# Early reload of the attention numerators into the V buffer, with the reciprocal step and the gate's load waits rearranged

A Trainium2 kernel in raw Bass, reviewed for correctness before it was run.

## The reference

~~~python
import numpy as np
import jax
import jax.numpy as jnp
def _softmax(x, axis=-1):
    return jax.nn.softmax(x, axis=axis)
def _gelu(x):
    return jax.nn.gelu(x, approximate=True)
def _silu(x):
    return jax.nn.silu(x)
def _sigmoid(x):
    return jax.nn.sigmoid(x)
def _layernorm(x, axis=-1, eps=1e-05):
    m = jnp.mean(x, axis=axis, keepdims=True)
    v = jnp.var(x, axis=axis, keepdims=True)
    return (x - m) / jnp.sqrt(v + eps)
def _scatter_add(tgt, idx, src, axis=0):
    return tgt.at[idx].add(src)
def _segment_sum(src, seg, n):
    return jax.ops.segment_sum(src, seg, n)
kernel_name = 'mk_seq_preln_d1_jaxref_r8_e08e81'
def setup_inputs(seed: int=0):
    np.random.seed(seed)
    _w = jnp.asarray
    def _L0_attn_setup():
        import jax, jax.numpy as jnp
        import numpy as np
        B, S, D = (2, 256, 128)
        H = 16
        K = 21
        HD = D // H
        def _tisa_bias(amplitudes, sharpness, offsets, seq_len):
            rel = jnp.arange(-(seq_len - 1), seq_len, dtype=jnp.float32)
            d = rel[None, None, :] - offsets[:, :, None]
            scores = amplitudes[:, :, None] * jnp.exp(-jnp.abs(sharpness)[:, :, None] * d * d)
            scores = scores.sum(axis=1)
            idx = jnp.arange(seq_len)
            rel_idx = idx[None, :] - idx[:, None] + (seq_len - 1)
            return scores[:, rel_idx]
        key = jax.random.key(seed)
        ks = jax.random.split(key, 7)
        x = jax.random.normal(ks[0], (B, S, D), dtype=jnp.float32)
        w_in = jax.random.normal(ks[1], (D, 3 * D), dtype=jnp.float32) * (1.0 / np.sqrt(D))
        w_gate = jax.random.normal(ks[2], (D, 2 * D), dtype=jnp.float32) * (1.0 / np.sqrt(D))
        b_gate = jnp.zeros((2 * D,), dtype=jnp.float32)
        amplitudes = jax.random.normal(ks[3], (H, K), dtype=jnp.float32) * 0.1
        sharpness = jax.random.uniform(ks[4], (H, K), dtype=jnp.float32, minval=0.05, maxval=0.3)
        max_fv, min_fv = (S // 2, 5)
        offsets = jax.random.uniform(ks[5], (H, K), dtype=jnp.float32, minval=-float(max_fv), maxval=float(max_fv))
        return {'x': x, 'w_in': w_in, 'w_gate': w_gate, 'b_gate': b_gate, 'amplitudes': amplitudes, 'sharpness': sharpness, 'offsets': offsets}
    _L0_attn_in = _L0_attn_setup()
    def _L0_ffn_setup():
        import jax, jax.numpy as jnp
        import numpy as np
        FP8_MAX = 448.0
        def quant_fp8(x):
            amax = jnp.max(jnp.abs(x)).astype(jnp.float32)
            scale = jnp.minimum(FP8_MAX / jnp.maximum(amax, 1e-12), FP8_MAX)
            x_fp8 = jnp.clip(x * scale, -FP8_MAX, FP8_MAX).astype(jnp.float8_e4m3fn)
            return (x_fp8, 1.0 / scale)
        key = jax.random.key(seed)
        k1, k2, k3 = jax.random.split(key, 3)
        B, S, IN, OUT = (4, 1024, 128, 128)
        input = jax.random.normal(k1, (B, S, IN), dtype=jnp.float32)
        bound = 1.0 / np.sqrt(IN)
        weight = jax.random.uniform(k2, (OUT, IN), dtype=jnp.float32, minval=-bound, maxval=bound)
        bias = jax.random.uniform(k3, (OUT,), dtype=jnp.float32, minval=-bound, maxval=bound)
        return {'input': input, 'weight': weight, 'bias': bias}
    _L0_ffn_in = _L0_ffn_setup()
    _d = {'L0_attn_x': _L0_attn_in['x'], 'L0_attn_w_in': _L0_attn_in['w_in'], 'L0_attn_w_gate': _L0_attn_in['w_gate'], 'L0_attn_b_gate': _L0_attn_in['b_gate'], 'L0_attn_amplitudes': _L0_attn_in['amplitudes'], 'L0_attn_sharpness': _L0_attn_in['sharpness'], 'L0_attn_offsets': _L0_attn_in['offsets'], 'L0_ffn_weight': _L0_ffn_in['weight'], 'L0_ffn_bias': _L0_ffn_in['bias']}
    _x0 = _d['L0_attn_x']
    _d['L0_attn_x'] = jax.random.normal(jax.random.fold_in(jax.random.key(seed), 1), (4, 1024, 128), dtype=_x0.dtype)
    del _x0
    return _d
def reference(L0_attn_x, L0_attn_w_in, L0_attn_w_gate, L0_attn_b_gate, L0_attn_amplitudes, L0_attn_sharpness, L0_attn_offsets, L0_ffn_weight, L0_ffn_bias):
    def _L0_attn_ref(x, w_in, w_gate, b_gate, amplitudes, sharpness, offsets):
        import jax, jax.numpy as jnp
        import numpy as np
        B, S, D = (2, 256, 128)
        H = 16
        K = 21
        HD = D // H
        def _tisa_bias(amplitudes, sharpness, offsets, seq_len):
            rel = jnp.arange(-(seq_len - 1), seq_len, dtype=jnp.float32)
            d = rel[None, None, :] - offsets[:, :, None]
            scores = amplitudes[:, :, None] * jnp.exp(-jnp.abs(sharpness)[:, :, None] * d * d)
            scores = scores.sum(axis=1)
            idx = jnp.arange(seq_len)
            rel_idx = idx[None, :] - idx[:, None] + (seq_len - 1)
            return scores[:, rel_idx]
        b, s, d = x.shape
        proj = x @ w_in
        k, v, q = jnp.split(proj, 3, axis=-1)
        def heads(t):
            return t.reshape(b, s, H, HD).transpose(0, 2, 1, 3)
        q, k, v = (heads(q), heads(k), heads(v))
        scale = 1.0 / jnp.sqrt(jnp.float32(HD))
        scores = jnp.einsum('bhqd,bhkd->bhqk', q, k) * scale
        scores = scores + _tisa_bias(amplitudes, sharpness, offsets, s)[None]
        weights = jax.nn.softmax(scores, axis=-1)
        attn = jnp.einsum('bhqk,bhkd->bhqd', weights, v)
        out = attn.transpose(0, 2, 1, 3).reshape(b, s, d)
        gated = out @ w_gate + b_gate
        a, g = jnp.split(gated, 2, axis=-1)
        return a * jax.nn.sigmoid(g)
    def _L0_ffn_ref(input, weight, bias):
        import jax, jax.numpy as jnp
        import numpy as np
        FP8_MAX = 448.0
        def quant_fp8(x):
            amax = jnp.max(jnp.abs(x)).astype(jnp.float32)
            scale = jnp.minimum(FP8_MAX / jnp.maximum(amax, 1e-12), FP8_MAX)
            x_fp8 = jnp.clip(x * scale, -FP8_MAX, FP8_MAX).astype(jnp.float8_e4m3fn)
            return (x_fp8, 1.0 / scale)
        prev_shape = input.shape
        x2d = input.reshape(-1, weight.shape[1])
        w_fp8, w_scale = quant_fp8(weight)
        x_fp8, x_scale = quant_fp8(x2d)
        acc = jnp.matmul(x_fp8.astype(jnp.float32), w_fp8.astype(jnp.float32).T)
        out2d = (acc * (x_scale * w_scale) + bias).astype(jnp.bfloat16)
        out = out2d.reshape(*prev_shape[:-1], weight.shape[0]).astype(input.dtype)
        return out
    x = L0_attn_x
    x = x + _L0_attn_ref(_layernorm(x, axis=-1), L0_attn_w_in, L0_attn_w_gate, L0_attn_b_gate, L0_attn_amplitudes, L0_attn_sharpness, L0_attn_offsets)
    x = x + _L0_ffn_ref(_layernorm(x, axis=-1), L0_ffn_weight, L0_ffn_bias)
    return x
_drawn_inputs = setup_inputs
def setup_inputs(seed=0):
    import zlib
    import numpy as np
    out = dict(_drawn_inputs(seed))
    spreads = {'L0_attn_b_gate': (0.0, 0.1)}
    factors = {'L0_attn_amplitudes': 64.0, 'L0_attn_sharpness': 64.0, 'L0_attn_offsets': 64.0}
    for name, (base, spread) in spreads.items():
        noise = np.random.default_rng([zlib.crc32(name.encode()), seed]).standard_normal(out[name].shape)
        drawn = base * np.exp(spread * noise) if base else spread * noise
        out[name] = jnp.asarray(drawn.astype(out[name].dtype))
    for name, factor in factors.items():
        out[name] = (out[name] * factor).astype(out[name].dtype)
    return out
~~~

## The kernel before

This version passed the check below.

Parts that the change does not touch are left out, as marked.

~~~python
from contextlib import ExitStack
import numpy as np
import concourse.bass as bass
from concourse import mybir
F32 = mybir.dt.float32
F16 = mybir.dt.float16
BF16 = mybir.dt.bfloat16
I32 = mybir.dt.int32
ALU = mybir.AluOpType
ACT = mybir.ActivationFunctionType
AX = mybir.AxisListType
B, S, D = 4, 1024, 128
H, KB = 16, 21
HD = D // H
P = 128
NTOK = B * S
NT = NTOK // P
TB = S // P
HALF = 512
PAIRS = H * KB
PG = 3
PP = PAIRS // PG
GN = 2 * S
T128W = 2 * S - P
T64W = 2 * S - 64
NH2 = H // 2
VW = 32
EPS = 1e-5
QSCALE = float(HD) ** -0.5
SAFE = 60.0
FP8_MAX = 448.0
DPG = 3
WARM_START = 26
WARM_GATE = 48
SETS = 4
LAG = 2
DPH = DPG * TB
RECIPROCAL = 5
ROW = 64
def attention_block(nc, io, out):
    with ExitStack() as ctx:
        def sb(name, shape, dt):
            return ctx.enter_context(nc.sbuf_tensor(name, shape, dt))
        def sem(name):
            return ctx.enter_context(nc.semaphore(name))
        def dram(name, shape, dt):
            return nc.dram_tensor(name, shape, dt, kind="Internal").ap()
        q_dram = dram("q_scratch", [2, P, 2, B, HALF], F16)
        k_dram = dram("k_scratch", [2, P, NTOK], F16)
        g_dram = dram("g_scratch", [32, GN], F32)
        gh_dram = dram("gh_scratch", [32, GN], F16)
        gl_dram = dram("gl_scratch", [32, GN], F16)
        m_dram = dram("m_scratch", [H, NTOK], F16)
        o_dram = dram("o_scratch", [B, H, HD, S], F32)
        r_dram = dram("r_scratch", [2, B, S], F32)
        bg_dram = dram("bg_scratch", [3, 2 * D], BF16)
        x_sb = sb("x_sb", [P, NT, D], F32)
        ident = sb("ident", [P, P], F32)
        win = sb("win", [P, 3 * D], F32)
# ... lines 60 to 67 left out
        ident2 = sb("ident2", [P, 64], F16)
        v_all = sb("v_all", [P, NT, D], F32)
        stats = sb("stats", [P, NT, 6], F32)
        mv = sb("mv", [P, NT, 2], F32)
# ... lines 72 to 75 left out
        qb = [sb(f"qb{p}", [P, B * HALF], F16) for p in range(2)]
        kb = [sb(f"kb{p}", [P, NTOK], F16) for p in range(2)]
        t64s = sb("t64s", [P, 2, 2 * S], F16)
        t64 = [t64s[:, p, :] for p in range(2)]
        t128 = [sb(f"t128_{p}", [P, 2 * S], F32) for p in range(2)]
        vst = [sb(f"vst{p}", [P, NT, VW], F32) for p in range(2)]
        pbuf = sb("pbuf", [P, 8, S], F32)
        dc = [sb(f"dc{p}", [P, B * S // P], F32) for p in range(2)]
        rd = sb("rd", [P, S], F32)
        o_sbs = sb("o_sbs", [P, 2, S], F32)
        o_sb = [o_sbs[:, p, :] for p in range(2)]
        big = pbuf[:, :, :].rearrange("p a c -> p (a c)")
        xn = big[:, 0:NTOK].rearrange("p (n d) -> p n d", d=D)
        xT = big[:, NTOK:2 * NTOK]
        split = sb("split", [P, 4, NTOK], F16)
        splitf = split[:, :, :].rearrange("p a c -> p (a c)").bitcast(F32)
        gauss = [t128[0][0:PP, :], t128[1][0:PP, :], o_sbs[0:PP, :, :].rearrange("p a c -> p (a c)")]
        ps = ctx.enter_context(nc.psum_tensor("ps", [P, 8, HALF], F32))
# ... lines 94 to 162 left out
        first_in = sem("first_in")
        vst_in = sem("vst_in")
        groups_done = sem("groups_done")
        o_ready = [sem(f"o_ready{c}") for c in range(2)]
        o_stored = [sem(f"o_stored{p}") for p in range(2)]
        g_row = sem("g_row")
        g_stored = sem("g_stored")
        def tiles(b):
            return slice(b * TB, (b + 1) * TB)
        def cols(b):
            return slice(b * S, (b + 1) * S)
        def back(b):
# ... lines 175 to 183 left out
        def load_qk(eng, h, p, done):
            for c in range(2):
                for rep in range(2):
                    r = ROW * c + 16 * rep
                    eng.dma_start(qb[p][r:r + 16, :],
                                  q_dram.rearrange("a (h d) c b n -> c h a d (b n)", d=HD)[c, h]).then_inc(done, 16)
            for c in range(2):
                for hl in range(2):
                    for rep in range(2):
                        r = ROW * c + 16 * hl + 8 * rep
                        eng.dma_start(kb[p][r:r + 8, :],
                                      k_dram.rearrange("a (h d) n -> h a d n", d=HD)[h, hl]).then_inc(done, 16)
        def store_qk(eng, b, done):
            for ready, part, hl in ((qh_ready, 0, 0), (kh_ready, 2, 0), (ql_ready, 1, 1), (kl_ready, 3, 1)):
                eng.wait_ge(ready, b + 1)
                src = split[:, part, cols(b)]
                if part < 2:
                    eng.dma_start(q_dram[hl, :, :, b, :], src.rearrange("p (c n) -> p c n", n=HALF))\
                       .then_inc(done, 16)
                else:
                    eng.dma_start(k_dram[hl, :, cols(b)], src).then_inc(done, 16)
        def load_maxima(eng, h, p, done):
            for c in range(2):
                eng.dma_start(qb[p][ROW * c + 32:ROW * c + 33, :],
                              m_dram[h, :].rearrange("(o b c n) -> c o b n", o=1, c=2, n=HALF)[c]).then_inc(done, 16)
        LOADS = 17
        QK_LOADS = 12
        LOADS_G = 13
        def copy_v(eng, h, p):
            eng.tensor_copy(vst[p][:, :, 0:HD], v_all[:, :, :].rearrange("p n (h d) -> p h n d", d=HD)[:, h])\
               .then_inc(vst_in, 1)
        x_t = io["x"].rearrange("b (n p) d -> p (b n) d", p=P)
        NEG1_PAIR = float(np.array([-1.0, -1.0], np.float16).view(np.float32)[0])
        fills = [[(zeros[:, :].bitcast(F32), 0.0), (minus_half[:, :], -0.5), (ones_row[:, :], 1.0),
                  (bg_ones[:, :], 1.0)], []]
        for p in range(2):
# ... lines 220 to 224 left out
            fills[p].append((vst[p][:, :, :], 0.0))
            fills[p].append((vst[p][:, :, HD:HD + 1], 1.0))
        fills[1].append((rd[:, :], 1.0))
        FILLS0 = len(fills[0])
        FILLS = FILLS0 + len(fills[1])
        with nc.Block() as block:
            @block.sync
            def _(eng):
                def load_x(b):
                    eng.dma_start(x_sb[:, tiles(b), :], x_t[:, tiles(b), :]).then_inc(x_in[b], 16)
                load_x(0)
                with nc.allow_non_contiguous_dma(reason="336 parameters"):
                    for dst, name in ((off, "offsets"), (shp, "sharpness"), (amp, "amplitudes")):
                        eng.dma_start(dst[:, :], io[name].rearrange("h k -> (h k)")
# ... lines 239 to 266 left out
                for ready, part, dst, rows in ((qh_ready, 0, qb[0], (0, 16)), (ql_ready, 1, qb[0], (8, 24)),
                                               (kh_ready, 2, kb[0], (0, 8)), (kl_ready, 3, kb[0], (16, 24))):
                    eng.wait_ge(ready, B)
                    for c in range(2):
# ... lines 271 to 273 left out
                        for r in rows:
                            eng.dma_start(dst[ROW * c + r:ROW * c + r + HD, :], src).then_inc(first_in, 16)
            @block.gpsimd
            def _(eng):
# ... lines 278 to 324 left out
            def _(eng):
# ... lines 326 to 335 left out
                def turn(b):
                    eng.wait_ge(xnT_ready, b + 1)
                    eng.activation(xT[:, cols(b)], banks(0, 2), ACT.Copy).then_inc(xT_ready, 1)
                def q_high(b):
                    eng.wait_ge(q_ready, b + 1)
                    eng.activation(split[:, 0, back(b)], banks(2, 2), ACT.Copy, scale=QSCALE).then_inc(qh_ready, 1)
                def k_high(b):
                    eng.wait_ge(k_ready, b + 1)
                    eng.activation(split[:, 2, cols(b)], banks(4, 2), ACT.Copy).then_inc(kh_ready, 1)
                def v_copy(b):
                    eng.wait_ge(v_ready, b + 1)
                    eng.activation(v_all[:, tiles(b), :].rearrange("p n d -> p (n d)"), banks(6, 2), ACT.Copy)\
                       .then_inc(v_copied, 1)
                def k_square(b):
                    eng.wait_ge(kh_ready, b + 1)
                    eng.activation(sq[b][:, 1, :], split[:, 2, cols(b)], ACT.Square).then_inc(sqk_ready, 1)
                for step, n in ((square, 0), (turn, 0), (square, 1), (q_high, 0), (square, 2), (gaussian, 0),
                                (turn, 1), (k_high, 0), (v_copy, 0), (gaussian, 1), (q_high, 1), (turn, 2),
# ... lines 354 to 535 left out
        g_turned = sem("g_turned")
        zsum = [pbuf[:, i, :] for i in range(2)]
        with nc.Block() as block:
            @block.sync
            def _(eng):
                f = eng.value_load(flag[0:1, 0:1], min_val=0, max_val=1)
                with eng.If(f == 1):
                    eng.wait_ge(first_in, 16 * 16)
                    eng.wait_ge(head_in[0], 16 * (LOADS - QK_LOADS))
# ... lines 545 to 547 left out
                    eng.wait_ge(g_again, 16 * 4 * 2)
                    with eng.Fori(0, H) as h:
                        eng.wait_ge(g_row, h + 1)
                        eng.sem_inc(g_steps, 1)
# ... lines 552 to 565 left out
            def _(eng):
                f = eng.value_load(flag[0:1, 0:1], min_val=0, max_val=1)
                with eng.If(f == 1):
                    with eng.Fori(0, H) as h:
                        eng.wait_ge(g_loaded, h * (16 * LOADS_G) + 16 * LOADS_G)
                        for n in range(NT):
# ... lines 572 to 584 left out
            def _(eng):
                f = eng.value_load(flag[0:1, 0:1], min_val=0, max_val=1)
                with eng.If(f == 1):
                    with eng.Fori(0, H) as h:
                        for n in range(NT):
                            c0 = (n % TB) * P
                            eng.wait_ge(g_scores, h * NT + (n + 1))
                            eng.tensor_tensor(zsum[n % 2], banks(2 * (n % 2), 2), t128[0][:, c0:c0 + S],
                                              ALU.add).then_inc(g_summed, 1)
                            eng.wait_ge(g_summed, h * NT + (n + 1))
                            eng.tensor_reduce(m_sb[:, n:n + 1], zsum[n % 2], AX.X, ALU.max).then_inc(g_max, 1)
                        eng.wait_ge(g_turned, h + 1)
                        eng.wait_ge(g_stored, h * 16 + 16)
                        eng.tensor_copy(m_row[:, :], ps[0:NT, 4, 0:P]).then_inc(g_row, 1)
        queue_steps = sem("queue_steps")
        sd_ready = sem("sd_ready")
        den_in = [sem(f"den_in{p}") for p in range(2)]
        inv_ready = [sem(f"inv_ready{p}") for p in range(2)]
        inv_out = [sem(f"inv_out{p}") for p in range(2)]
        rd_in = sem("rd_in")
        o_norm = sem("o_norm")
        half_done = sem("half_done")
        sp_ready = sem("sp_ready")
        z_ready = sem("z_ready")
        p_ready = sem("p_ready")
        pd_ready = sem("pd_ready")
        GPH = TB
        def copy_half(eng, p, c):
            src, dst = ps[:, 6 + c, :], o_sb[p][:, S - 1 - c * HALF:(S - 1 - (c + 1) * HALF if c == 0 else None):-1]
            if c == 0:
                return eng.tensor_copy(dst, src)
            return eng.activation(dst, src, ACT.Copy)
        def settled(eng, s, value):
            eng.wait_ge(s, value)
            eng.sem_inc(queue_steps, 1)
        def in_range(h):
            return nc.s_assert_within(
                h, 0, H - 1, skip_runtime_bounds_check_because="the branches around it keep it in range")
        def slot(g, b):
            n = 4 * (g % SETS) + b
            return pbuf[:, n, :] if n < 8 else splitf[:, (n - 8) * S:(n - 7) * S]
        def slots(g, n):
            k = 4 * (g % SETS)
            return big[:, k * S:(k + n) * S] if k < 8 else splitf[:, (k - 8) * S:(k - 8 + n) * S]
        def unit(k):
            return 2 * (k % 2)
        def send_denominators(eng, p):
            eng.dma_start(dc[p][:, :], o_sb[p][HD:P:32, :]).then_inc(den_in[p], 16)
        def spread_inverses(eng, p):
            for b in range(B):
                r = r_dram[p, b]
                eng.dma_start(rd[32 * b:32 * b + HD, :],
                              bass.AP(tensor=r.tensor, offset=r.offset, ap=[[0, HD], [1, S]])).then_inc(rd_in, 16)
        with nc.Block() as block:
            @block.sync
            def _(eng):
                def load(h, p):
                    h = in_range(h)
                    load_qk(eng, h, p, head_in[p])
                    load_bias(eng, h, p, head_in[p])
                    load_bias_parts(eng, h, p, head_in[p])
                    load_maxima(eng, h, p, head_in[p])
                def normalise_and_store(h, p, before):
                    h = in_range(h)
                    settled(eng, inv_ready[p], before + 1)
                    eng.dma_start(r_dram[p].rearrange("b (j c) -> (b j) c", c=B * S // P), dc[p][:, :])\
                       .then_inc(inv_out[p], 16)
                    settled(eng, inv_out[p], before * 16 + 16)
                    spread_inverses(eng, p)
                    settled(eng, o_norm, h + 1)
                    for b in range(B):
                        eng.dma_start(o_dram[b][h],
                                      o_sb[p][32 * b:32 * b + HD, :]).then_inc(o_stored[p], 16)
                eng.wait_ge(first_in, 16 * 16)
                eng.sem_inc(head_in[0], 16 * QK_LOADS)
# ... lines 660 to 663 left out
                eng.wait_ge(bg_out, 16)
                eng.dma_start(bg_rows[:, :], bg_dram).then_inc(bg_out, 16)
                eng.wait_ge(qk_out, 16 * 4 * B)
                eng.wait_ge(bg_out, 32)
                eng.wait_ge(filled, FILLS)
                eng.sem_inc(queue_steps, 1)
                with eng.Fori(0, NH2) as i:
                    settled(eng, groups_done, i * (2 * GPH) + SETS)
                    with eng.If(i > 0):
                        settled(eng, o_ready[0], i * 2 + 1)
                        settled(eng, o_ready[1], i * 2 + 1)
                        send_denominators(eng, 1)
                    load(i * 2 + 1, 1)
                    with eng.If(i > 0):
                        normalise_and_store(i * 2 - 1, 1, i - 1)
                    settled(eng, groups_done, i * (2 * GPH) + (GPH + SETS))
                    settled(eng, o_ready[0], i * 2 + 2)
                    settled(eng, o_ready[1], i * 2 + 2)
                    send_denominators(eng, 0)
                    with eng.If(i < NH2 - 1):
                        load(i * 2 + 2, 0)
                    normalise_and_store(i * 2, 0, i)
            @block.gpsimd
            def _(eng):
                for n, (dst, value) in enumerate(fills[1]):
                    eng.wait_ge(filled, FILLS0 + n)
                    eng.memset(dst, value).then_inc(filled, 1)
                eng.wait_ge(filled, FILLS)
                eng.sem_inc(queue_steps, 1)
                with eng.Fori(0, NH2) as i:
                    settled(eng, groups_done, i * (2 * GPH) + SETS)
                    copy_v(eng, in_range(i * 2 + 1), 1)
                    with eng.If(i > 0):
                        settled(eng, rd_in, i * (2 * 16 * B))
                        eng.tensor_tensor(o_sb[1], o_sb[1], rd[:, :], ALU.mult).then_inc(o_norm, 1)
                    settled(eng, groups_done, i * (2 * GPH) + (GPH + SETS))
                    with eng.If(i < NH2 - 1):
                        copy_v(eng, in_range(i * 2 + 2), 0)
                    settled(eng, rd_in, i * (2 * 16 * B) + 16 * B)
                    eng.tensor_tensor(o_sb[0], o_sb[0], rd[:, :], ALU.mult).then_inc(o_norm, 1)
            @block.tensor
            def _(eng):
                def scores(i, g, b):
                    p, t = (g // GPH) % 2, g % GPH
# ... lines 708 to 736 left out
                def products(i, g, c):
                    p, t = (g // GPH) % 2, g % GPH
                    if c == 0:
                        eng.wait_ge(pd_ready, i * (2 * GPH) + (g + 1))
                        eng.wait_ge(p_ready, i * (2 * GPH) + (g + 1))
                        if t == 0:
                            eng.wait_ge(vst_in, i * 2 + (p + 1))
                    if t == 0:
                        eng.wait_ge(o_ready[c], i * 2 + (p + 1))
# ... lines 746 to 753 left out
                for g in range(LAG):
                    for b in range(B):
                        scores(0, g, b)
                    if g < LAG - 1:
                        bias(0, g)
                with eng.Fori(0, NH2) as i:
                    for g in range(2 * GPH):
                        if g + LAG < 2 * GPH:
# ... lines 762 to 769 left out
                        if g + LAG == 2 * GPH:
                            with eng.If(i < NH2 - 1):
                                scores(i, g + LAG, 0)
                            bias(i, g + LAG - 1)
                        else:
                            with eng.If(i < NH2 - 1):
                                scores(i, g + LAG, 0)
                                bias(i, g + LAG - 1)
                        products(i, g, 0)
                        with eng.If(i < NH2 - 1):
                            scores(i, g + LAG, 1)
                        products(i, g, 1)
                        with eng.If(i < NH2 - 1):
                            for b in range(2, B):
                                scores(i, g + LAG, b)
            @block.vector
            def _(eng):
                def add_bias(i, g, b):
# ... lines 788 to 791 left out
                    eng.tensor_tensor(slot(g, b), banks(unit(k), 2), t128[p][:, t * P:t * P + S],
                                      ALU.add).then_inc(z_ready, 1)
                with eng.Fori(0, NH2) as i:
                    for g in range(2 * GPH):
                        if g == SETS // 2:
                            eng.wait_ge(qk_out, 16 * 4 * B)
                        for b in range(DPG):
                            add_bias(i, g, b)
                            if b == 0 and g == LAG - 1:
                                with eng.If(i > 0):
                                    eng.wait_ge(half_done, i * 2)
                                    eng.wait_ge(o_stored[1], i * (16 * B))
                                    copy_half(eng, 1, 0).then_inc(o_ready[0], 1)
                            if b == 0 and g == GPH + LAG - 1:
                                eng.wait_ge(half_done, i * 2 + 1)
                                eng.wait_ge(o_stored[0], i * (16 * B) + 16 * B)
                                copy_half(eng, 0, 0).then_inc(o_ready[0], 1)
                        if g == RECIPROCAL:
                            with eng.If(i > 0):
                                eng.wait_ge(den_in[1], i * 16)
                                eng.reciprocal(dc[1][:, :], dc[1][:, :]).then_inc(inv_ready[1], 1)
                        if g == GPH + RECIPROCAL:
                            eng.wait_ge(den_in[0], i * 16 + 16)
                            eng.reciprocal(dc[0][:, :], dc[0][:, :]).then_inc(inv_ready[0], 1)
                eng.wait_ge(half_done, H)
                eng.wait_ge(o_stored[1], NH2 * 16 * B)
                copy_half(eng, 1, 0).then_inc(o_ready[0], 1)
            @block.scalar
            def _(eng):
                with eng.Fori(0, NH2) as i:
                    for g in range(2 * GPH):
                        if g == SETS // 2:
                            eng.wait_ge(qk_out, 16 * 4 * B)
                        eng.wait_ge(sp_ready, i * (2 * GPH) + (g + 1))
                        eng.wait_ge(groups_done, i * (2 * GPH) + (g + 1))
                        eng.activation(slot(g, DPG), banks(4, 2), ACT.Exp).then_inc(pd_ready, 1)
                        if g == LAG - 1:
                            with eng.If(i > 0):
                                eng.wait_ge(groups_done, i * (2 * GPH) + SETS)
                                eng.wait_ge(o_stored[1], i * (16 * B))
                                copy_half(eng, 1, 1).then_inc(o_ready[1], 1)
                        if g == GPH + LAG - 1:
                            eng.wait_ge(groups_done, i * (2 * GPH) + (GPH + SETS))
                            eng.wait_ge(o_stored[0], i * (16 * B) + 16 * B)
                            copy_half(eng, 0, 1).then_inc(o_ready[1], 1)
                        eng.wait_ge(z_ready, i * (2 * DPH) + DPG * (g + 1))
                        eng.activation(slots(g, DPG), slots(g, DPG), ACT.Exp).then_inc(p_ready, 1)
                eng.wait_ge(groups_done, H * GPH + SETS)
                eng.wait_ge(o_stored[1], NH2 * 16 * B)
                copy_half(eng, 1, 1).then_inc(o_ready[1], 1)
            num = [pbuf[:, b, :] for b in range(B)]
            PAIR = 2
            NP = NT // PAIR
            PB = NP // B
            gate = o_sbs[:, :, :].rearrange("p a (n c) -> p (a n) c", c=PAIR * D)
            NG = 8
            xn2 = splitf[:, 0:NTOK].rearrange("p (n d) -> p n d", d=D)
            xn2T = splitf[:, NTOK:2 * NTOK]
            expo = v_all[:, :, :].rearrange("p n d -> p (n d)")
            x8T = kb[0][:, :].bitcast(BF16)
            yb = kb[1][:, :].bitcast(BF16)
            w8T = sb("w8T", [P, D], BF16)
            wv = sb("wv", [P, D], F32)
            wexpo = sb("wexpo", [P, D], F32)
            amax = sb("amax", [P, B + 2], F32)
            srow = sb("srow", [1, 8], F32)
            scol = sb("scol", [P, 4], F32)
            NORM, TURN = 5, 7
            VT = 5
            num_in = [sem(f"num_in{b}") for b in range(B)]
            gated = sem("gated")
            sig_ready = sem("sig_ready")
            prod_ready = sem("prod_ready")
            x1_ready = sem("x1_ready")
            var2_ready = sem("var2_ready")
            rstd2_ready = sem("rstd2_ready")
            shift_ready = sem("shift_ready")
            xn2v_ready = sem("xn2v_ready")
            xn2s_ready = sem("xn2s_ready")
            xn2T_ps = sem("xn2T_ps")
            xn2T_ready = sem("xn2T_ready")
            amax_ready = sem("amax_ready")
            wT_ps = sem("wT_ps")
            amaxT_ps = sem("amaxT_ps")
            srow_ready = sem("srow_ready")
            scol_ps = sem("scol_ps")
            scol_ready = sem("scol_ready")
            wv_ready = sem("wv_ready")
            xs_ready = sem("xs_ready")
            expo_ready = sem("expo_ready")
            sum_ready = sem("sum_ready")
            sumv_ready = sem("sumv_ready")
            shift = sb("shift", [P, NT], F32)
            x8_ready = sem("x8_ready")
            w8_ready = sem("w8_ready")
            y_ps = sem("y_ps")
            y_ready = sem("y_ready")
            out_ready = sem("out_ready")
            outv_ready = sem("outv_ready")
            out_stored = sem("out_stored")
            out_t = out.rearrange("b (n p) d -> p (b n) d", p=P)
            HT = TB // 2
            half = [slice(NT - TB, NT - HT), slice(NT - HT, NT)]
            @block.sync
            def _(eng):
                def load_num(b):
                    eng.dma_start(num[b][0:P - HD, :], o_dram[b, 0:H - 1]).then_inc(num_in[b], 16)
                eng.wait_ge(o_ready[0], H + 1)
                eng.wait_ge(o_ready[1], H + 1)
                send_denominators(eng, 1)
                eng.wait_ge(o_stored[0], 16 * B * (NH2 + 1))
                eng.wait_ge(o_stored[1], 16 * B * NH2)
                load_num(0)
                eng.wait_ge(inv_ready[1], NH2)
                eng.dma_start(r_dram[1].rearrange("b (j c) -> (b j) c", c=B * S // P), dc[1][:, :])\
                   .then_inc(inv_out[1], 16)
                load_num(1)
                eng.wait_ge(inv_out[1], 16 * NH2)
                r = r_dram[1]
                eng.dma_start(rd[:, :], bass.AP(tensor=r.tensor, offset=r.offset, ap=[[S, B], [0, P // B], [1, S]]))\
                   .then_inc(rd_in, 16)
                load_num(2)
                load_num(3)
                eng.wait_ge(o_norm, H)
                for b in range(B):
                    eng.dma_start(num[b][P - HD:P, :], o_sb[1][32 * b:32 * b + HD, :]).then_inc(num_in[b], 16)
                for b in range(B - 1):
                    eng.wait_ge(out_ready, b + 1)
                    eng.dma_start(out_t[:, tiles(b), :], x_sb[:, tiles(b), :]).then_inc(out_stored, 16)
                eng.wait_ge(outv_ready, 1)
                eng.dma_start(out_t[:, half[1], :], x_sb[:, half[1], :]).then_inc(out_stored, 16)
                eng.wait_ge(out_ready, B)
                eng.dma_start(out_t[:, half[0], :], x_sb[:, half[0], :]).then_inc(out_stored, 16)
                eng.wait_ge(out_stored, 16 * (B + 1))
            @block.gpsimd
            def _(eng):
                def residual(j):
                    eng.wait_ge(prod_ready, j + 1)
                    xs = x_sb[:, PAIR * j:PAIR * (j + 1), :].rearrange("p n d -> p (n d)")
                    eng.tensor_tensor(xs, xs, gate[:, j % NG, :], ALU.add).then_inc(x1_ready, 1)
                def inverse_std(b):
                    eng.wait_ge(var2_ready, b + 1)
                    eng.tensor_scalar(st[:, 1, tiles(b)], mv[:, tiles(b), 1], EPS, None, ALU.add)\
                       .then_inc(rstd2_ready, 1)
# ... lines 936 to 938 left out
                for j in range(NP + 3):
                    if j < NP:
                        residual(j)
                    if j >= PB + 2 and (j - PB - 2) % PB == 0:
                        inverse_std((j - PB - 2) // PB)
                def round_up(b):
                    eng.wait_ge(expo_ready, b + 1)
                    eng.tensor_tensor(xn2T[:, cols(b)], xn2T[:, cols(b)], expo[:, cols(b)], ALU.add)\
                       .then_inc(sum_ready, 1)
                def last_residual(t, c, ready):
                    eng.wait_ge(y_ready, ready)
                    xs = x_sb[:, t, :].rearrange("p n d -> p (n d)")
                    eng.tensor_tensor(xs, xs, yb[:, c], ALU.add).then_inc(out_ready, 1)
                for b in range(1, B):
                    round_up(b)
                for b in range(B - 1):
                    last_residual(tiles(b), cols(b), b + 1)
                last_residual(half[0], slice(NTOK - S, NTOK - S + S // 2), B)
            @block.tensor
            def _(eng):
                eng.transpose(ps[:, 4, 0:P], wffn[:, :], ident[:, :]).then_inc(wT_ps, 1)
                def spread_maximum(col, bank, n):
                    eng.wait_ge(amax_ready, n + 1)
                    eng.transpose(ps[0:1, bank, 0:P], amax[:, col:col + 1], ident[:, :]).then_inc(amaxT_ps, 1)
                    eng.wait_ge(srow_ready, n + 1)
                    eng.matmul(ps[:, bank, 256:258], ones_row[:, :], srow[:, 2 * n:2 * n + 2],
                               start=True, stop=True).then_inc(scol_ps, 1)
                spread_maximum(B + 1, 5, 0)
                eng.wait_ge(o_ready[0], H + 1)
                eng.wait_ge(o_ready[1], H + 1)
                for _ in range(WARM_GATE):
                    eng.matmul(ps[:, 0, :], zeros[:, 0:P], zeros[:, :], start=True, stop=True)
                def gate_products(j):
                    if j == 0:
                        eng.wait_ge(num_in[0], 32)
                    if j == PB:
                        for b in range(1, B):
                            eng.wait_ge(num_in[b], 32)
                    if j >= 4:
                        eng.wait_ge(prod_ready, j - 3)
                    for m in range(PAIR):
                        n = PAIR * j + m
                        dst = ps[:, j % 4, m * 2 * D:(m + 1) * 2 * D]
                        eng.matmul(dst, num[n // TB][:, (n % TB) * P:(n % TB + 1) * P], wgate[:, :],
                                   start=True, stop=False)
                        last = eng.matmul(dst, bg_ones[:, :], bg_rows[:, :], start=False, stop=True)
                    last.then_inc(gated, 1)
                def turn(b):
                    eng.wait_ge(xn2v_ready, b + 1)
                    eng.wait_ge(xn2s_ready, b + 1)
                    if b == 0:
                        eng.wait_ge(wv_ready, 1)
                        eng.wait_ge(scol_ready, 1)
                    if b >= 2:
                        eng.wait_ge(xn2T_ready, b - 1)
                    for n in range(TB):
                        last = eng.transpose(banks(4 + 2 * (b % 2), 2)[:, n * P:(n + 1) * P],
                                             xn2[:, b * TB + n, :], ident[:, :])
                    last.then_inc(xn2T_ps, 1)
                for j in range(NP):
                    gate_products(j)
                    if j >= PB - 1 + TURN and (j - PB + 1 - TURN) % PB == 0:
                        turn((j - PB + 1 - TURN) // PB)
                turn(B - 2)
                turn(B - 1)
# ... lines 1004 to 1018 left out
            def _(eng):
# ... lines 1020 to 1034 left out
                def turn(b):
                    eng.wait_ge(xn2T_ps, b + 1)
                    eng.activation(xn2T[:, cols(b)], banks(4 + 2 * (b % 2), 2), ACT.Copy).then_inc(xn2T_ready, 1)
                for j in range(NP):
                    sigmoid(j)
                    if j >= PB - 1 + NORM and (j - PB + 1 - NORM) % PB == 0:
                        normalise((j - PB + 1 - NORM) // PB)
                    if j >= PB - 1 + TURN + 1 and (j - PB - TURN) % PB == 0:
                        turn((j - PB - TURN) // PB)
                normalise(B - 2)
                turn(B - 2)
# ... lines 1046 to 1048 left out
                for b in range(B):
                    eng.wait_ge(xn2T_ready, b + 1)
                    eng.activation(xn2T[:, cols(b)], xn2T[:, cols(b)], ACT.Copy, scale=scol[:, 0:1])\
                       .then_inc(xs_ready, 1)
            @block.vector
            def _(eng):
# ... lines 1055 to 1072 left out
                scales(B + 1, 5, 0)
                eng.wait_ge(den_in[1], 16 * NH2)
                eng.reciprocal(dc[1][:, :], dc[1][:, :]).then_inc(inv_ready[1], 1)
                eng.wait_ge(wv_ready, 1)
# ... lines 1077 to 1088 left out
                def stats_of(j):
                    eng.wait_ge(x1_ready, j + 1)
                    for n in range(PAIR * j, PAIR * (j + 1)):
                        last = eng.bn_stats(stats[:, n, :], x_sb[:, n, :])
                    if (j + 1) % PB == 0:
                        chain(eng, last)
                        for n in range((j + 1) * PAIR - TB, (j + 1) * PAIR):
# ... lines 1096 to 1111 left out
                for j in range(NP + 2):
                    if j < NP:
                        product(j)
                    if 2 <= j < NP + 2:
                        stats_of(j - 2)
                    if j >= PB - 1 + NORM and (j - PB + 1 - NORM) % PB == 0:
                        normalise((j - PB + 1 - NORM) // PB)
                    if PB + 1 + NORM <= j < NP + 2 and (j - PB - 1 - NORM) % PB == 0:
                        largest((j - PB - 1 - NORM) // PB)
                largest(B - 2)
                normalise(B - 1)
# ... lines 1123 to 1127 left out
                def exponents_of(b):
                    eng.wait_ge(xs_ready, b + 1)
                    exponents(xn2T[:, cols(b)], expo[:, cols(b)]).then_inc(expo_ready, 1)
                def round_up(b):
                    eng.wait_ge(expo_ready, b + 1)
                    eng.tensor_tensor(xn2T[:, cols(b)], xn2T[:, cols(b)], expo[:, cols(b)], ALU.add)\
                       .then_inc(sumv_ready, 1)
                def round_down(b, summed, n):
                    eng.wait_ge(summed, n)
                    chain(eng, eng.tensor_tensor(x8T[:, cols(b)], xn2T[:, cols(b)], expo[:, cols(b)], ALU.subtract))
                    held(x8T[:, cols(b)], x8_ready)
                def finish(b, h=None):
                    n = TB if h is None else HT
# ... lines 1141 to 1163 left out
                xs = x_sb[:, half[1], :].rearrange("p n d -> p (n d)")
                eng.tensor_tensor(xs, xs, yb[:, NTOK - S // 2:NTOK], ALU.add).then_inc(outv_ready, 1)
_INS = {"L0_attn_x": "x", "L0_attn_w_in": "w_in", "L0_attn_w_gate": "w_gate", "L0_attn_b_gate": "b_gate",
        "L0_attn_amplitudes": "amplitudes", "L0_attn_sharpness": "sharpness", "L0_attn_offsets": "offsets",
        "L0_ffn_weight": "w_ffn", "L0_ffn_bias": "ffn_bias"}
def kernel(**inputs):
# ... lines 1170 to 1173 left out
    consts = {
        "c_ident": np.eye(P, dtype=np.float32),
        "c_ident2": np.concatenate([np.eye(64), np.eye(64)]).astype(np.float16),
        "c_sel": (pair[:, :, None] == np.arange(32)).astype(np.float32),
        "c_hsel": (np.arange(P)[:, None] // HD == np.arange(32)).astype(np.float32),
        "c_rel": (np.arange(GN) - (S - 1)).astype(np.float32),
    }
# ... lines 1181 to 1184 left out
    for name, a in arrays.items():
        short = _INS[name[3:]] if name[3:] in _INS else name
        io[short] = nc.dram_tensor(name, a.shape, mybir.dt.from_np(a.dtype), kind="ExternalInput").ap()
    out = nc.dram_tensor("out_0", (B, S, D), F32, kind="ExternalOutput").ap()
# ... lines 1189 to 1192 left out
~~~

## The change

The change hides most of the reload of attention outputs from DRAM behind the last trip of the head loop. The numerator tiles `num` move from `pbuf` to `v_all`, which is free once the last V slice has been copied, and `expo` takes over the first half of `pbuf`. Heads 0 to 13 are loaded inside the last trip, head 14 straight after the loop, and head 15 from `o_sb[1]` as before. The reciprocals run two groups earlier, and the gate matmuls wait for each batch's numerators just before that batch needs them.

~~~diff
--- before.py
+++ after.py
@@ -34,9 +34,9 @@
 WARM_GATE = 48
 SETS = 4
 LAG = 2
 DPH = DPG * TB
-RECIPROCAL = 5
+RECIPROCAL = 3
 ROW = 64
 def attention_block(nc, io, out):
     with ExitStack() as ctx:
         def sb(name, shape, dt):
@@ -606,8 +606,9 @@
         half_done = sem("half_done")
         sp_ready = sem("sp_ready")
         z_ready = sem("z_ready")
         p_ready = sem("p_ready")
+        num_in = [sem(f"num_in{b}") for b in range(B)]
         pd_ready = sem("pd_ready")
         GPH = TB
         def copy_half(eng, p, c):
             src, dst = ps[:, 6 + c, :], o_sb[p][:, S - 1 - c * HALF:(S - 1 - (c + 1) * HALF if c == 0 else None):-1]
@@ -627,8 +628,11 @@
             k = 4 * (g % SETS)
             return big[:, k * S:(k + n) * S] if k < 8 else splitf[:, (k - 8) * S:(k - 8 + n) * S]
         def unit(k):
             return 2 * (k % 2)
+        num_all = v_all[:, :, :].rearrange("p n d -> p (n d)")
+        num = [num_all[:, cols(b)] for b in range(B)]
+        EARLY = (H - 2) * HD
         def send_denominators(eng, p):
             eng.dma_start(dc[p][:, :], o_sb[p][HD:P:32, :]).then_inc(den_in[p], 16)
         def spread_inverses(eng, p):
             for b in range(B):
@@ -681,9 +685,18 @@
                     settled(eng, o_ready[1], i * 2 + 2)
                     send_denominators(eng, 0)
                     with eng.If(i < NH2 - 1):
                         load(i * 2 + 2, 0)
+                    with eng.If(i > NH2 - 2):
+                        eng.wait_ge(vst_in, H)
+                        eng.wait_ge(o_stored[0], 16 * B * NH2)
+                        eng.wait_ge(o_stored[1], 16 * B * NH2)
+                        for b in range(B):
+                            eng.dma_start(num[b][0:EARLY, :], o_dram[b, 0:H - 2]).then_inc(num_in[b], 16)
                     normalise_and_store(i * 2, 0, i)
+                eng.wait_ge(o_stored[0], 16 * B * (NH2 + 1))
+                for b in range(B):
+                    eng.dma_start(num[b][EARLY:EARLY + HD, :], o_dram[b, H - 2]).then_inc(num_in[b], 16)
             @block.gpsimd
             def _(eng):
                 for n, (dst, value) in enumerate(fills[1]):
                     eng.wait_ge(filled, FILLS0 + n)
@@ -838,17 +851,16 @@
                         eng.activation(slots(g, DPG), slots(g, DPG), ACT.Exp).then_inc(p_ready, 1)
                 eng.wait_ge(groups_done, H * GPH + SETS)
                 eng.wait_ge(o_stored[1], NH2 * 16 * B)
                 copy_half(eng, 1, 1).then_inc(o_ready[1], 1)
-            num = [pbuf[:, b, :] for b in range(B)]
+            expo = big[:, 0:NTOK]
             PAIR = 2
             NP = NT // PAIR
             PB = NP // B
             gate = o_sbs[:, :, :].rearrange("p a (n c) -> p (a n) c", c=PAIR * D)
             NG = 8
             xn2 = splitf[:, 0:NTOK].rearrange("p (n d) -> p n d", d=D)
             xn2T = splitf[:, NTOK:2 * NTOK]
-            expo = v_all[:, :, :].rearrange("p n d -> p (n d)")
             x8T = kb[0][:, :].bitcast(BF16)
             yb = kb[1][:, :].bitcast(BF16)
             w8T = sb("w8T", [P, D], BF16)
             wv = sb("wv", [P, D], F32)
@@ -857,9 +869,8 @@
             srow = sb("srow", [1, 8], F32)
             scol = sb("scol", [P, 4], F32)
             NORM, TURN = 5, 7
             VT = 5
-            num_in = [sem(f"num_in{b}") for b in range(B)]
             gated = sem("gated")
             sig_ready = sem("sig_ready")
             prod_ready = sem("prod_ready")
             x1_ready = sem("x1_ready")
@@ -893,26 +904,18 @@
             HT = TB // 2
             half = [slice(NT - TB, NT - HT), slice(NT - HT, NT)]
             @block.sync
             def _(eng):
-                def load_num(b):
-                    eng.dma_start(num[b][0:P - HD, :], o_dram[b, 0:H - 1]).then_inc(num_in[b], 16)
                 eng.wait_ge(o_ready[0], H + 1)
                 eng.wait_ge(o_ready[1], H + 1)
                 send_denominators(eng, 1)
-                eng.wait_ge(o_stored[0], 16 * B * (NH2 + 1))
-                eng.wait_ge(o_stored[1], 16 * B * NH2)
-                load_num(0)
                 eng.wait_ge(inv_ready[1], NH2)
                 eng.dma_start(r_dram[1].rearrange("b (j c) -> (b j) c", c=B * S // P), dc[1][:, :])\
                    .then_inc(inv_out[1], 16)
-                load_num(1)
                 eng.wait_ge(inv_out[1], 16 * NH2)
                 r = r_dram[1]
                 eng.dma_start(rd[:, :], bass.AP(tensor=r.tensor, offset=r.offset, ap=[[S, B], [0, P // B], [1, S]]))\
                    .then_inc(rd_in, 16)
-                load_num(2)
-                load_num(3)
                 eng.wait_ge(o_norm, H)
                 for b in range(B):
                     eng.dma_start(num[b][P - HD:P, :], o_sb[1][32 * b:32 * b + HD, :]).then_inc(num_in[b], 16)
                 for b in range(B - 1):
@@ -968,13 +971,10 @@
                 eng.wait_ge(o_ready[1], H + 1)
                 for _ in range(WARM_GATE):
                     eng.matmul(ps[:, 0, :], zeros[:, 0:P], zeros[:, :], start=True, stop=True)
                 def gate_products(j):
-                    if j == 0:
-                        eng.wait_ge(num_in[0], 32)
-                    if j == PB:
-                        for b in range(1, B):
-                            eng.wait_ge(num_in[b], 32)
+                    if j % PB == 0:
+                        eng.wait_ge(num_in[j // PB], 48)
                     if j >= 4:
                         eng.wait_ge(prod_ready, j - 3)
                     for m in range(PAIR):
                         n = PAIR * j + m
~~~

## The check

The check is the build for the chip, then a run in the instruction-level simulator with its race detector on. The run must end, and the outputs must be finite and agree with the reference within bounds. The ways it can end:

A. it passes
B. a data race: two accesses to the same memory (SBUF, PSUM or DRAM) that nothing orders, a PSUM bank conflict among them
C. a semaphore race: a wait that different increments can meet, or an increment or clear that is not ordered with a wait and can change what the wait sees
D. deadlock or hang: instructions wait on each other for ever, whether the build finds the cycle, the simulator stops, or the run times out
E. NaN or inf turns up in an output or on the way
F. wrong values: finite, but they differ from the reference by more than the check allows
G. a read of memory that was never written or still holds another tile's data, or an access out of bounds
H. the build refuses the kernel: no space, an operand or instruction that the hardware rules do not allow, or a check of the builder such as low-precision accumulation
I. the chip stops the program with an error

## The review, before the run

**`v_all` reuse.** Its last readers are the `copy_v` calls on gpsimd. `vst_in` gets 8 increments for odd heads, 7 for even heads in the loop, and one earlier increment for head 0, which the tensor engine's first wait of 1 implies. The total is 16, so `eng.wait_ge(vst_in, H)` covers every read before the early DMAs overwrite it. Safe.

**`o_dram` reads.** The loop's waits imply that both `o_stored` semaphores start 64 ahead. `o_stored[0]` at 512 means seven stores, heads 0 to 12. `o_stored[1]` at 512 means seven stores, heads 1 to 13. That is exactly `o_dram[b, 0:H - 2]`. Head 14 waits for 576, which is `16 * B * (NH2 + 1)`. Safe.

**`num_in` counts.** Each batch gets three DMAs: rows 0:112, 112:120 and 120:128. The total is 48, and the only wait is for 48. No partial wait exists that a different increment could meet.

**`expo` in `pbuf[0:4]`.** The last readers there are the final products. Scalar waits `groups_done` at `H * GPH + SETS` before its epilogue work, and vector writes `expo` only after `xs_ready`. Ordered.

**`RECIPROCAL = 3`.** At g = 3 vector waits `den_in[1]`. Sync sends it after both `o_ready` copies, which happen at g = 1. At g = 11 the copies come at g = 9. Sync's path to either send also needs the previous head's normalisation, whose reciprocal came eight groups earlier. No cycle found.

**The early block on sync.** Its waits depend on gpsimd work from earlier in the trip and on stores already issued. No deadlock.

**`o_sbs` reuse as `gate`, the place that deserves the least trust.** `gate` has eight slots of 256 columns over `o_sbs`. Slots 0 to 3 are `o_sb[0]` and slots 4 to 7 are `o_sb[1]`. Head 15 goes to `num` through four DMAs that read `o_sb[1]`: `eng.dma_start(num[b][P - HD:P, :], o_sb[1][32 * b:32 * b + HD, :])`. Each reads all 1024 columns of eight partitions and signals only `num_in[b]`.

The old gate code waited at `j == PB` for `num_in[1]`, `num_in[2]` and `num_in[3]`. With `PB = 4`, that is exactly when `gate[:, j % NG, :]` moves into `o_sb[1]`. That wait therefore protected both the matmul operands and the source of the four DMAs.

The new code waits at j = 4 for `num_in[1]` alone; `num_in[2]` is first waited for at j = 8 and `num_in[3]` at j = 12. `gated` reaches 5 with only batches 0 and 1 known to have landed. The sigmoid/product stage may then fill `gate[:, 4, :]`, which is `o_sb[1][:, 0:256]` on all 128 partitions.

The DMAs for b = 2 and b = 3 read partitions 64:72 and 96:104 of those columns and need not have finished. Sharing the sync queue does not help: the Trainium skill's page "DMA: Bandwidth & Descriptors" gives the completion semaphore as the ordering to rely on, and these two DMAs are issued after the one being waited for. `o_norm` orders the multiply before the DMA reads, not the reads before the gate writes.

The sigmoid and product bodies are not shown. They could hold another wait on `num_in`, but the old tensor wait made one unnecessary. Slots 0 to 3 are fine, since the head-14 store from `o_sb[0]` finishes before the head-14 load that `num_in[0]` counts.

In simulated time the DMAs probably land before j = 4, so values may come out right. A race detector that follows ordering should still report a DMA read against an engine write in `o_sb[1]`.

**Shapes, space, numerics.** `num_all[:, cols(b)]` is [128, 1024] fp32, `EARLY` is 112, and no new SBUF is taken. The arithmetic is unchanged.

Chances: A 14%, B 76%, C 2%, D 3%, E 1%, F 2%, G 1%, H 1%, I 0%.

Forecast: B.

## The result

The version failed with a data race.

~~~text
RaceCondition: Single-core race (core 0)
WRITE(o_sbs) without proper synchronization with prior op READ(o_sbs) that updates num_in2 to 48, but this WRITE only waited on num_in2 >= 16. The prior op is SDMA packets on HWDGE queue of SP (qSPDynamicHW) engines 0,1,2,3,4,5,6,7 (#476 on engine 0).
Prior Instruction I-2587 :  SP DMACopy out=[dt.float32@v_all_set+493568:[[4096, 8], [1, 1024]]] in=[dt.float32@o_sbs_set+132096:[[2048, 8], [1, 1024]]] queue=qSPDynamicHW mode=Copy oob_is_err=True cce_op=AluOpType.bypass single_packet=False ant_dge_precooked=False  update:S[num_in2]+=16
Current Instruction I-2903 : ACT Activation wait:S[gated]>=5 out=[dt.float32@o_sbs_set+1024:[[2048, 128], [1, 256]]] in=[dt.float32@ps_set+128:[[4096, 128], [256, 2], [1, 128]], 0, 1, 0] func=ActivationFunctionType.Sigmoid  update:S[sig_ready]++1
~~~

## The repair

A later version passed the same check. Against the failing version:

~~~diff
--- before.py
+++ after.py
@@ -25,19 +25,19 @@
 T64W = 2 * S - 64
 NH2 = H // 2
 VW = 32
 EPS = 1e-5
 QSCALE = float(HD) ** -0.5
 SAFE = 60.0
 FP8_MAX = 448.0
 DPG = 3
 WARM_START = 26
-WARM_GATE = 48
+WARM_GATE = 46
 SETS = 4
 LAG = 2
 DPH = DPG * TB
 RECIPROCAL = 3
 ROW = 64
 def attention_block(nc, io, out):
     with ExitStack() as ctx:
         def sb(name, shape, dt):
             return ctx.enter_context(nc.sbuf_tensor(name, shape, dt))
@@ -850,19 +850,19 @@
                         eng.wait_ge(z_ready, i * (2 * DPH) + DPG * (g + 1))
                         eng.activation(slots(g, DPG), slots(g, DPG), ACT.Exp).then_inc(p_ready, 1)
                 eng.wait_ge(groups_done, H * GPH + SETS)
                 eng.wait_ge(o_stored[1], NH2 * 16 * B)
                 copy_half(eng, 1, 1).then_inc(o_ready[1], 1)
             expo = big[:, 0:NTOK]
             PAIR = 2
             NP = NT // PAIR
             PB = NP // B
-            gate = o_sbs[:, :, :].rearrange("p a (n c) -> p (a n) c", c=PAIR * D)
+            gate = pbuf[:, 4:6, :].rearrange("p a (n c) -> p (a n) c", c=PAIR * D)
             NG = 8
             xn2 = splitf[:, 0:NTOK].rearrange("p (n d) -> p n d", d=D)
             xn2T = splitf[:, NTOK:2 * NTOK]
             x8T = kb[0][:, :].bitcast(BF16)
             yb = kb[1][:, :].bitcast(BF16)
             w8T = sb("w8T", [P, D], BF16)
             wv = sb("wv", [P, D], F32)
             wexpo = sb("wexpo", [P, D], F32)
             amax = sb("amax", [P, B + 2], F32)
~~~

## Which parts matter

Each of these was run through the same check:

- only the part of the repair at lines 34 to 34 (from `WARM_GATE = 48`) of the failing version: failed with a data race, as before
- only the part of the repair at lines 859 to 859 (from `gate = o_sbs[:, :, :].rearrange("p a (n c) -> p (a n) c", c=PAIR * D)`) of the failing version: passed the check

## Why

**The fault.** Two uses of `o_sbs` meet in the epilogue. The sync engine still reads `o_sb[1]` when it sends head 15 to the numerators: `eng.dma_start(num[b][P - HD:P, :], o_sb[1][32 * b:32 * b + HD, :]).then_inc(num_in[b], 16)`. The same memory is the gate buffer: `gate = o_sbs[:, :, :].rearrange("p a (n c) -> p (a n) c", c=PAIR * D)`. Its eight slots are 256 columns wide. Slots 0 to 3 lie in `o_sb[0]` and slots 4 to 7 in `o_sb[1]`.

The only link in the printed code from the DMA reads to the gate writes runs through the tensor engine's wait on `num_in`. Before the change, `if j == PB:` waited for `num_in[1]`, `num_in[2]` and `num_in[3]`. With `PB` = 16 / 4 = 4, that was exactly the trip on which the gate enters `o_sb[1]`. After the change, `eng.wait_ge(num_in[j // PB], 48)` waits at j = 4 for `num_in[1]` only. Batch 2 is waited for at j = 8 and batch 3 at j = 12.

**The message, decoded.**

- The source offset is 132096 = 64 × 2048 + 1024, which is partition 64 in `o_sb[1]`, so b = 2.
- The destination offset is 493568 = 120 × 4096 + 2048, which is row 120 in the columns of batch 2. This is the head-15 DMA, the third on `num_in2`, bringing it to 48.
- The writer is a Sigmoid activation that waits `gated` >= 5. `gated` rises once per trip of `gate_products`, so it follows j = 4.
- Its output at `o_sbs_set+1024`, 256 columns on 128 partitions, is slot 4.

Nothing makes that write wait for the DMA's completion. By the same waits, the batch 3 read is also unordered against slots 4 to 7, and batch 2 against slots 5 to 7. The tool printed only one pair, so those others are read from the code.

The four DMAs share a queue, but that gives no cover. The waited-for DMA (b = 1) is issued before the two unprotected ones (b = 2, 3).

**The repair.** The line that moves `gate` to `pbuf[:, 4:6, :]` removes the fault. Run alone it passed; `WARM_GATE` alone failed as before. `WARM_GATE` only changes how many warm-up matmuls run and has no part in the race.

The move is a cure: writer and DMA reader no longer share bytes, so no order is needed. The new place holds 2 × 1024 = 8 × 256 columns, so `NG` still fits. It does not overlap `expo`, which is `pbuf[0:4]`. Its last readers are the head loop's products, and the scalar engine waits `groups_done` at `H * GPH + SETS` before its last copy and the epilogue.

Restoring the waits for batches 1 to 3 at j = 4, now at 48, should also order the pair, at the cost of the finer waiting (not run).

**Not settled.** The message says the write waited on `num_in2 >= 16`. No such wait is printed, and the evidence does not show how the detector derives 16. Whether the values came out wrong in simulation is also unknown.

## On a chip

The code leaves the order open on a chip too: a late DMA could carry the gate's values into head 15's numerators for batch 2 or 3, which would give finite wrong outputs. This rests on the code and on the Trainium skill's page "DMA: Bandwidth & Descriptors", which gives the completion semaphore as the ordering a kernel author has. No chip run is shown, and whether the DMAs finish in time there is not known.

## The review in hindsight

The review was right in letter and cause. The deciding step was to ask what else the removed wait protected: it noted that `j == PB` "is exactly when `gate[:, j % NG, :]` moves into `o_sb[1]`". It then listed which `num_in` semaphores are known at j = 4.

It predicted the writer's trip and `gate[:, 4, :]`, and named both exposed partition ranges. The tool reported the b = 2 one, 64:72. It also closed slots 0 to 3 through the head-14 store.

One remark stays untested: that the DMAs "probably land before j = 4" in simulated time. No line or run settles that, and the forecast of a race did not depend on it.

## What to carry to other kernels

When a wait is narrowed or moved later, list every buffer it ordered, not only the operands of the instruction behind it. A wait for a DMA's full completion count also shows that this DMA has read its source, and a later writer of that source may be relying on it. Compute the trip on which a rotating buffer first enters the shared memory and compare it with the semaphore counts known there. Moving one user to memory that is already idle can remove the conflict without restoring the wait.
